# A change to a kernel

A Trainium2 kernel in raw Bass. Each change is traced through the code before it is run; then its result is given, and at the end why.

## The inputs

From the reference program:

~~~python
kernel_name = 'mk_decoder_preln_d2_seqx_r8_7674d2'
~~~

The reference program's inputs, by name, type and shape:

~~~text
x: float32 [16, 64, 256]
ctx_2048: float32 [16, 64, 256]
pos_BxS2: int32 [16, 64]
itok_BxS_4096_4607: int32 [16, 64]
mask_BxS2_ik0: int32 [16, 64]
L0_attn_Wqkv_w: float32 [768, 256]
L0_attn_Wqkv_b: float32 [768]
L0_attn_out_w: float32 [256, 256]
L0_attn_out_b: float32 [256]
L0_xattn_Wq: float32 [256, 256]
L0_xattn_bq: float32 [256]
L0_xattn_Wk: float32 [256, 256]
L0_xattn_bk: float32 [256]
L0_xattn_Wv: float32 [256, 256]
L0_xattn_bv: float32 [256]
L0_xattn_Wo: float32 [256, 256]
L0_xattn_bo: float32 [256]
L0_xattn_ln_gamma: float32 [256]
L0_xattn_ln_beta: float32 [256]
L0_xattn_residual_scale: float32 []
L0_ffn_norm_w: float32 [256]
L0_ffn_gate_w: float32 [32, 256]
L0_ffn_w13: float32 [32, 256, 256]
L0_ffn_w2: float32 [32, 128, 256]
L0_ffn_shared_gate_w: float32 [256, 128]
L0_ffn_shared_up_w: float32 [256, 128]
L0_ffn_shared_down_w: float32 [128, 256]
L1_attn_w_qkv: float32 [768, 256]
L1_attn_w_o: float32 [256, 256]
L1_xattn_Wq: float32 [2048, 256]
L1_xattn_Wk: float32 [512, 256]
L1_xattn_Wv: float32 [512, 256]
L1_xattn_Wo: float32 [256, 2048]
L1_xattn_q_norm_w: float32 [128]
L1_xattn_k_norm_w: float32 [128]
L1_ffn_gate_w: float32 [64, 256]
L1_ffn_gu_w: float32 [64, 128, 256]
L1_ffn_dp_w: float32 [64, 256, 64]
L1_ffn_sh_gate_w: float32 [64, 256]
L1_ffn_sh_up_w: float32 [64, 256]
L1_ffn_sh_down_w: float32 [256, 64]
L1_ffn_sh_gate1_w: float32 [1, 256]
~~~

## The kernel

This version passes the check below. Parts that the changes do not touch are left out, as marked.

~~~python
import numpy as np
import concourse.bass as bass
from concourse import mybir
from contextlib import ExitStack
F32 = mybir.dt.float32
F16 = mybir.dt.float16
I32 = mybir.dt.int32
U32 = mybir.dt.uint32
ALU = mybir.AluOpType
ACT = mybir.ActivationFunctionType
AX = mybir.AxisListType
P = 128
B, S, D = 16, 64, 256
NT = B * S // P
# ... lines 15 to 48 left out
def skewed(eng, early, mixed, late):
# ... lines 50 to 56 left out
    late(NT - 1, 1)
def there(n, count=NT):
    return type(n) is not int or 0 <= n < count
def attention16(nc, C, tag, kind, w, ahead=None):
# ... lines 61 to 63 left out
    with m.stack:
# ... lines 65 to 93 left out
        (var_ok, rstd_ok, hn_ok, turned, hT_ok, qk_ok, q_out, k_out, v_ok, v_out, s_ok, s_out,
         exp_ok, pt_ok, pt_out, o_ok, o_out, ct_ok, ct_out, proj_ok, zeroed, dve_step, dve_d,
         dvar_ok, drstd_ok, x_step, r_step, l_step, cs_ok, m_free, dn_ok, pool_step) = m.sems(tag, "var_ok rstd_ok hn_ok turned hT_ok qk_ok q_out k_out"
                                 " v_ok v_out s_ok s_out exp_ok pt_ok pt_out o_ok o_out ct_ok ct_out proj_ok"
# ... lines 98 to 141 left out
        def _(act):
            def h_out(n, u):
                act.wait_ge(turned, n + 1)
                act.activation(hT[:, u, :, :], p_tp[:, 0:DC, :], ACT.Copy).then_inc(hT_ok, 1)
# ... lines 146 to 154 left out
            def exps(n, u):
                act.wait_ge(s_out, n + 1)
                act.activation(sc[:, u, :, :], sc[:, u, :, :], ACT.Exp, scale=QSCALE).then_inc(exp_ok, 1)
            def pt_copy(n, u):
                act.wait_ge(pt_ok, n + 1)
                act.activation(PT[:, u, :, :], p_tp, ACT.Copy).then_inc(pt_out, 1)
# ... lines 161 to 164 left out
            def early(n, u):
                h_out(0, 0)
                q_copy(0, 0)
                h_out(1, 1)
                exps(0, 0)
            def mixed(n, u, n1, u1):
                q_copy(n1, u1)
                if not cross:
                    pt_copy(n, u)
                ct_copy(n, u)
                if there(n + 2):
                    h_out(n + 2, u)
                exps(n1, u1)
            def late(n, u):
                if not cross:
                    pt_copy(n, u)
                ct_copy(n, u)
            skewed(act, early, mixed, late)
        @block.tensor
        def _(pe):
# ... lines 185 to 222 left out
            def turn_probs(n, u):
                pe.wait_ge(exp_ok, n + 1)
                for pr in range(NP):
                    ins = pe.transpose(p_tp[:, pr, :], sc[:, u, 2 * pr:2 * pr + 2, :].rearrange("p a k -> p (a k)"), ident[:, :])
                ins.then_inc(pt_ok, 1)
            def pv(n, u):
                pe.wait_ge(exp_ok if cross else pt_out, n + 1)
                pe.wait_ge(v_out, n + 1)
                E = sc[:, u, :, :].rearrange("p (a c) k -> p a (c k)", c=2)
                for pr in range(NP):
                    lhs = E[:, pr, :] if cross else PT[:, u, pr, :]
                    ins = pe.matmul(p_o[:, pr // 4, 2 * OW * (pr % 4):2 * OW * (pr % 4 + 1)], lhs,
                                    V2[:, u, pr, :, :].rearrange("p b c -> p (b c)"), start=True, stop=True)
                ins.then_inc(o_ok, 1)
            def turn_ctx(n, u):
                pe.wait_ge(o_out, n + 1)
# ... lines 239 to 241 left out
            def project(n, u):
                pe.wait_ge(ct_out, n + 1)
                for c in range(DC):
                    ins = pe.matmul(p_m[:, 0:D], cT[:, u, c, :], wo[:, c, :], start=(c == 0), stop=(c == DC - 1))
                ins.then_inc(proj_ok, 1)
# ... lines 247 to 254 left out
            def mixed(n, u, n1, u1):
                qk(n1, u1)
                if not cross:
                    turn_probs(n, u)
                if type(n) is int and n == 0:
# ... lines 260 to 262 left out
                values(n1, u1)
                pv(n, u)
                scores(n1, u1)
                pe.wait_ge(v_out, n1 + 1)
                turn_ctx(n, u)
                if there(n + 2):
                    turn(n + 2, u)
                project(n, u)
            def late(n, u):
                if not cross:
                    turn_probs(n, u)
                pv(n, u)
                pe.wait_ge(m_free, n)
                turn_ctx(n, u)
                project(n, u)
            skewed(pe, early, mixed, late)
        @block.vector
        def _(dve):
# ... lines 281 to 300 left out
            def v_copy(n, u):
                dve.wait_ge(v_ok, n + 1)
                for b in range(2):
                    for par in range(2):
                        src = p_m[S * b:S * b + S, 0:D].rearrange("p (n a d) -> p n a d", a=2, d=HD)[:, :, par, :]
                        dst = V2[64 * par:64 * par + 64, u, :, b, par * (HD + 1):par * (HD + 1) + HD]
                        if causal:
                            ins = dve.tensor_copy(dst, src)
                        else:
                            bias = bv[S * b:S * b + S, :].rearrange("p (n a d) -> p n a d", a=2, d=HD)[:, :, par, :]
                            ins = dve.tensor_tensor(dst, src, bias, ALU.add)
                ins.then_inc(v_out, 1)
# ... lines 313 to 329 left out
            def o_norm(n, u):
# ... lines 331 to 355 left out
                ins.then_inc(o_out, 1)
            def residual(n, u):
                xt = x[:, bass.ds(n, 1), :].rearrange("p a d -> p (a d)")
                dve.wait_ge(proj_ok, n + 1)
                if causal:
                    dve.tensor_tensor(xt, xt, p_m[:, 0:D], ALU.add).then_inc(m_free, 1)
                elif biased:
                    dve.tensor_tensor(dl[:, u, :], p_m[:, 0:D], bo[:, :], ALU.add).then_inc(m_free, 1)
                    dve.wait_ge(m_free, n + 1)
                    dve.tensor_tensor(xt, xt, dl[:, u, :], ALU.add)
                else:
                    dve.tensor_tensor(dl[:, u, :], p_m[:, 0:D], bo[:, :], ALU.add).then_inc(m_free, 1)
                    dve.wait_ge(m_free, n + 1)
                    dve.tensor_scalar(dl[:, u, :], dl[:, u, :], C["rs"][:, 0:1], None, ALU.mult)
                    dve.drain()
                    dve.bn_stats(dst[:, :], dl[:, u, :])
                    dve.drain()
                    dve.bn_aggr(dmv[:, 0:2], dst[:, :]).then_inc(l_step, 1)
                    dve.wait_ge(l_step, n + 1)
                    dve.tensor_scalar(dmv[:, 2:3], dmv[:, 1:2], 1e-5, None, ALU.add).then_inc(dvar_ok, 1)
                    dve.wait_ge(drstd_ok, n + 1)
                    dve.tensor_scalar(dl[:, u, :], dl[:, u, :], dmv[:, 0:1], dmv[:, 3:4], ALU.subtract, ALU.mult).then_inc(dn_ok, 1)
            dve.wait_ge(loaded, nload)
            dve.wait_ge(zeroed, 3)
            def early(n, u):
# ... lines 381 to 385 left out
                v_copy(0, 0)
                soft(0, 0)
            def mixed(n, u, n1, u1):
                if there(n + 2):
                    norm_a(n + 2, u)
                k_mask(n1, u1)
                v_copy(n1, u1)
                o_norm(n, u)
                if there(n + 2):
                    norm_b(n + 2, u)
                soft(n1, u1)
                residual(n, u)
            def late(n, u):
                o_norm(n, u)
                residual(n, u)
            skewed(dve, early, mixed, late)
# ... lines 402 to 405 left out
XH, KVH, XD = 16, 4, 128
XSCALE = float(1.0 / np.sqrt(np.float32(XD)))
RH = XD // 2
KEYS = 2 * S
NTAB = B + NT
# ... lines 411 to 416 left out
def rope_tables(nc, C, a):
    m = Store(nc)
    with m.stack:
# ... lines 420 to 424 left out
        turns = m.sb("turns", [P, NTAB, RH])
# ... lines 426 to 428 left out
        with nc.Block() as block:
# ... lines 430 to 435 left out
            def _(dve):
# ... lines 437 to 444 left out
                for k in range(2):
                    then(dve.tensor_scalar(turns[:, :, :], ang[:, :, :], 1.0 / TWO_PI, 0.25 * k, ALU.mult, ALU.add))
                    then(dve.tensor_scalar(turns[:, :, :], turns[:, :, :], ROUND, None, ALU.add))
                    then(dve.tensor_scalar(turns[:, :, :], turns[:, :, :], -ROUND, None, ALU.add))
                    then(dve.scalar_tensor_tensor(red[:, k, :, :], turns[:, :, :], -PI_A, ang[:, :, :], ALU.mult, ALU.add))
                    then(dve.scalar_tensor_tensor(red[:, k, :, :], turns[:, :, :], -PI_B, red[:, k, :, :], ALU.mult, ALU.add))
                    then(dve.scalar_tensor_tensor(red[:, k, :, :], turns[:, :, :], -PI_C, red[:, k, :, :], ALU.mult, ALU.add))
# ... lines 452 to 454 left out
                for which, r in ((0, slice(0, B)), (1, slice(B, NTAB))):
                    n = r.stop - r.start
                    for half in range(2):
                        mine, other = slice(RH * half, RH * half + RH), slice(RH * (1 - half), RH * (1 - half) + RH)
                        dve.tensor_tensor(tc[:, r, mine], red[:, 1, r, :], bcast(nw[:, which, mine], 1, n), ALU.mult)
                        last = dve.scalar_tensor_tensor(ts[:, r, mine], red[:, 0, r, :], 2.0 * half - 1.0,
                                                        bcast(nw[:, which, other], 1, n), ALU.mult, ALU.mult)
                last.then_inc(step, 1)
                dve.wait_ge(step, done[0] + 1)
            @block.scalar
            def _(act):
                act.wait_ge(step, 18)
                act.activation(red[:, :, :, :], red[:, :, :, :], ACT.Sin).then_inc(trig, 1)
                act.wait_ge(trig, 1)
def attention128(nc, C, w):
    x, ident, neghalf, ctxT = C["x"], C["ident"], C["neghalf"], C["ctxT"]
    tc, ts = C["tab_c"], C["tab_s"]
    m = Store(nc)
    NSQ = XH + 2 * KVH
    with m.stack:
        sb, ps = m.sb, m.ps
        wq, wk, wv, wo, loaded = (w[k] for k in ("wq", "wk", "wv", "wo", "loaded"))
        st = sb("xst", [P, 2, 6])
        mv = sb("xmv", [P, 2, 4])
        hn = sb("xhn", [P, 2, D])
        kv = sb("xkv", [P, 2, DC, 2, KEYS])
        qr = sb("xqr", [P, NSQ, XD])
        t2 = sb("xt2", [P, 2, 4, XD])
        sq = sb("xsq", [P, 2, 4, XD])
        ss = sb("xss", [P, NSQ])
        sv = sb("xsv", [P, NSQ])
        sr = sb("xsr", [P, NSQ])
        V = sb("xV", [P, 2, 2, KVH, XD])
        QT = sb("xQT", [P, 2, XH, S])
        KT = sb("xKT", [P, 2 * KVH, KEYS])
        hT = sb("xhT", [P, 2, DC, P])
        E = sb("xE", [P, XH, KEYS])
        mx = sb("xmx", [P, XH])
        nb = sb("xnb", [P, XH])
        sm = sb("xsm", [P, XH])
        rc = sb("xrc", [P, XH])
        PT = sb("xPT", [P, 2, 4, P])
        OT = sb("xOT", [P, XH, 2, S])
        p_r = [ps(f"xpr{i}", [P, 4, XD]) for i in range(2)]
        p_t = [ps(f"xpt{i}", [P, 4, P]) for i in range(2)]
        p_s = [ps(f"xps{i}", [P, 4, KEYS]) for i in range(2)]
        p_o = [ps(f"xpo{i}", [P, 512]) for i in range(2)]
        (stat_ok, var_ok, rstd_ok, hn_ok, ctx_ok, r_ok, sq_ok, rope_ok, v_out, add_ok, ms_ok, sr_ok, ss_ok,
# ... lines 503 to 511 stand in the diff
            def root(n, u):
# ... lines 513 to 519 stand in the diff
                    ins = pool.tensor_copy(kv[:, u, c, :, S:KEYS], hT[:, u, c, :].rearrange("p (b k) -> p b k", b=2))
                ins.then_inc(ctx_ok, 1)
            def add(n, k):
                pool.wait_ge(rope_ok, n * 6 + k + 1)
                blk = qr[:, 4 * k:4 * k + 4, :]
                pool.tensor_tensor(blk, blk, t2[:, k % 2, :, :], ALU.add).then_inc(add_ok, 1)
            def rms_root(n, part):
                pool.wait_ge(ms_ok, n * 2 + part + 1)
                c = RMS[part]
                pool.tensor_tensor(sr[:, c], sv[:, c], neghalf[:, 0:1].to_broadcast([P, c.stop - c.start]), ALU.pow).then_inc(sr_ok, 1)
            def step(n1, u1):
                for k in range(4):
                    add(n1, k)
                rms_root(n1, 0)
                add(n1, 4)
                if type(n1) is not int or 1 <= n1 < NT - 1:
                    root(n1 + 1, 1 - u1)
                add(n1, 5)
                rms_root(n1, 1)
                if there(n1 + 1):
                    context(n1 + 1, 1 - u1)
            root(0, 0)
            root(1, 1)
            context(0, 0)
            step(0, 0)
            step(1, 1)
            with pool.Fori(0, (NT - 4) // 2) as i:
                step(i * 2 + 2, 0)
                step(i * 2 + 3, 1)
            step(NT - 2, 0)
            step(NT - 1, 1)
        @block.scalar
        def _(act):
            def turned(j, dst, src):
                act.wait_ge(t_ok, j + 1)
                act.activation(dst, src, ACT.Copy).then_inc(t_out, 1)
            def h_out(n, u, j, bank):
                turned(j, hT[:, u, :, :], p_t[bank][:, 0:DC, :])
            def qk_out(j, i, bank):
                if i < 4:
                    dst = QT[:, :, 4 * i:4 * i + 4, :]
                    turned(j, dst.rearrange("p b h q -> p h b q"), p_t[bank][:, :, :].rearrange("p h (b q) -> p h b q", b=2))
                else:
                    turned(j, KT[:, 4 * (i - 4):4 * (i - 4) + 4, :], p_t[bank][:, :, :])
            def square(n, k):
                act.wait_ge(r_ok, n * 8 + k + 1)
                act.activation(sq[:, SQI[k] % 2, :, :], p_r[k % 2][:, :, :], ACT.Square).then_inc(sq_ok, 1)
            def v_copy(n, u, k):
                act.wait_ge(r_ok, n * 8 + k + 1)
                act.activation(V[:, u, (k - 5) // 2, :, :], p_r[k % 2][:, :, :], ACT.Copy).then_inc(v_out, 1)
            def exps(n, k):
                act.wait_ge(nb_ok, n * 4 + k + 1)
                for i in range(4):
                    c = 4 * k + i
                    ins = act.activation(E[:, c, :], p_s[k % 2][:, i, :], ACT.Exp, bias=nb[:, c:c + 1], scale=XSCALE,
                                         accum_out=sm[:, c:c + 1])
                ins.then_inc(exp_ok, 1)
            def pt_copy(n, k, j, bank):
                turned(j, PT[:, k % 2, :, :], p_t[bank][:, :, :])
            def o_copy(n, u, k):
                act.wait_ge(o_ok, n * 4 + k + 1)
                act.activation(OT[:, 8 * (k % 2):8 * (k % 2) + 8, k // 2, :],
                               p_o[(u + k) % 2][:, :].rearrange("p (h q) -> p h q", q=S), ACT.Copy).then_inc(o_out, 1)
            def early(n, u):
                h_out(0, 0, 0, 0)
                h_out(1, 1, 1, 1)
                for k in (0, 1, 2, 3, 4):
                    square(0, k)
# ... lines 588 to 637 stand in the diff
        @block.tensor
        def _(pe):
            def turn_h(n, u, j, bank):
                pe.wait_ge(hn_ok, n + 1)
                for c in range(DC):
                    ins = pe.transpose(p_t[bank][:, c, :], hn[:, u, P * c:P * c + P], ident[:, :])
                ins.then_inc(t_ok, 1)
            def fill(n, u, k, first=False):
                freed = {0: (rope_ok, n * 6), 1: (v_out, n * 2), 2: (rope_ok, n * 6 + 1), 3: (rope_ok, n * 6 + 2),
                         4: (rope_ok, n * 6 + 3), 5: (rope_ok, n * 6 + 4), 6: (rope_ok, n * 6 + 5), 7: (v_out, n * 2 + 1)}
                pe.wait_ge(*freed[k])
                for c in range(DC):
                    if k < 4:
                        lhs, rhs = hT[:, u, c, :], wq[:, c, 512 * k:512 * k + 512]
                    else:
                        lhs, rhs = kv[:, u, c, (k - 4) // 2, :], (wk, wv)[k % 2][:, c, :]
                    ins = pe.matmul(p_r[k % 2][:, :, :].rearrange("p h d -> p (h d)"), lhs, rhs, start=(c == 0), stop=(c == DC - 1))
                ins.then_inc(r_ok, 1)
            def scores(n, k):
                b, half = k // 2, k % 2
                pe.wait_ge(exp_ok, n * 4 + max(k - 1, 0))
                for i in range(4):
                    h = 8 * half + 2 * i
                    ins = pe.matmul(p_s[k % 2][:, i, :], QT[:, b, h:h + 2, :].rearrange("p h q -> p (h q)"),
                                    KT[:, KVH * b + h // 4, :], start=True, stop=True)
                ins.then_inc(s_ok, 1)
            def turn_probs(n, k, j, bank):
                pe.wait_ge(e_ok, n * 4 + k + 1)
                pe.wait_ge(t_out, j - 1)
                for i in range(4):
                    ins = pe.transpose(p_t[bank][:, i, :], E[:, 4 * k + i, :], ident[:, :])
                ins.then_inc(t_ok, 1)
            def pv(n, u, k, j):
                pe.wait_ge(t_out, j + 1)
                if k == 1:
                    pe.wait_ge(x_ok, n)
                else:
                    pe.wait_ge(o_out, n * 4 + max(k - 1, 0))
                if k == 0:
                    pe.wait_ge(v_out, n * 2 + 2)
                for g in range(2):
# ... lines 679 to 692 stand in the diff
                for c in range(4):
                    ins = pe.transpose(p_t[bank][:, c, :], qr[:, 4 * i + c, :], ident[:, :])
                ins.then_inc(t_ok, 1)
            pe.wait_ge(loaded, 64)
            def early(n, u):
                turn_h(0, 0, 0, 0)
                turn_h(1, 1, 1, 1)
                pe.wait_ge(t_out, 1)
                for k in range(8):
# ... lines 702 to 760 stand in the diff
            def tile_of(n):
                return x[:, bass.ds(n, 1), :].rearrange("p a d -> p (a d)")
            def norm_a(n, u):
                dve.bn_stats(st[:, u, :], tile_of(n))
                dve.drain()
                dve.bn_aggr(mv[:, u, 0:2], st[:, u, :]).then_inc(stat_ok, 1)
                dve.wait_ge(stat_ok, n + 1)
                dve.tensor_scalar(mv[:, u, 2:3], mv[:, u, 1:2], 1e-5, None, ALU.add).then_inc(var_ok, 1)
            def norm_b(n, u):
                dve.wait_ge(rstd_ok, n + 1)
                dve.tensor_scalar(hn[:, u, :], tile_of(n), mv[:, u, 0:1], mv[:, u, 3:4], ALU.subtract, ALU.mult).then_inc(hn_ok, 1)
            def rope(n, i):
                k = RING[i]
                src, blk = p_r[k % 2], qr[:, 4 * i:4 * i + 4, :]
                row = n + B if i < 4 else n * 2 + (i - 4)
                dve.wait_ge(sq_ok, n * 6 + i + 1)
                if type(n) is not int or n * 6 + i > 1:
                    dve.wait_ge(add_ok, n * 6 + i - 1)
                cosw = tc[:, bass.ds(row, 1), :].rearrange("p a d -> p (a d)")
                sinw = ts[:, bass.ds(row, 1), :].rearrange("p a d -> p (a d)")
                dve.tensor_reduce(ss[:, 4 * i:4 * i + 4], sq[:, i % 2, :, :], AX.X, ALU.add).then_inc(ss_ok, 1)
                dve.tensor_tensor(blk, src[:, :, :], bcast(cosw, 1, 4), ALU.mult)
                for half in range(2):
                    mine, other = slice(RH * half, RH * half + RH), slice(RH * (1 - half), RH * (1 - half) + RH)
                    ins = dve.tensor_tensor(t2[:, i % 2, :, mine], src[:, :, other], bcast(sinw[:, mine], 1, 4), ALU.mult)
                ins.then_inc(rope_ok, 1)
            def mean_square(n, part):
                dve.wait_ge(ss_ok, n * 6 + (4, 6)[part])
                dve.tensor_scalar(sv[:, RMS[part]], ss[:, RMS[part]], 1.0 / XD, 1e-6, ALU.mult, ALU.add).then_inc(ms_ok, 1)
            def scale(n, i):
                dve.wait_ge(sr_ok, n * 2 + i // 4 + 1)
                dve.wait_ge(add_ok, n * 6 + i + 1)
                blk = qr[:, 4 * i:4 * i + 4, :]
                dve.tensor_tensor(blk, blk, bcast(sr[:, 4 * i:4 * i + 4], 2, XD), ALU.mult).then_inc(scaled, 1)
            def maxes(n, k):
                c = slice(4 * k, 4 * k + 4)
                dve.wait_ge(s_ok, n * 4 + k + 1)
                dve.tensor_reduce(mx[:, c], p_s[k % 2][:, :, :], AX.X, ALU.max).then_inc(max_ok, 1)
                dve.wait_ge(max_ok, n * 4 + k + 1)
                dve.tensor_scalar(nb[:, c], mx[:, c], -XSCALE, None, ALU.mult).then_inc(nb_ok, 1)
            def normalise(n, k):
                c = slice(4 * k, 4 * k + 4)
                dve.wait_ge(exp_ok, n * 4 + k + 1)
                dve.reciprocal(rc[:, c], sm[:, c]).then_inc(rc_ok, 1)
                dve.wait_ge(rc_ok, n * 4 + k + 1)
                dve.tensor_tensor(E[:, c, :], E[:, c, :], bcast(rc[:, c], 2, KEYS), ALU.mult).then_inc(e_ok, 1)
            def residual(n, u):
                dve.wait_ge(proj_ok, n + 1)
                dve.tensor_tensor(tile_of(n), tile_of(n), p_o[u][:, 0:D], ALU.add).then_inc(x_ok, 1)
            def early(n, u):
                norm_a(0, 0)
                norm_b(0, 0)
                norm_a(1, 1)
                norm_b(1, 1)
                for i in range(4):
                    rope(0, i)
                mean_square(0, 0)
                rope(0, 4)
                rope(0, 5)
                mean_square(0, 1)
                for i in range(6):
# ... lines 822 to 853 stand in the diff
                maxes(n, 3)
                normalise(n, 2)
                normalise(n, 3)
                residual(n, u)
            skewed(dve, early, mixed, late)
SQI = {0: 0, 1: 1, 2: 2, 3: 3, 4: 4, 6: 5}
RING = (0, 1, 2, 3, 4, 6)
RMS = (slice(0, XH), slice(XH, XH + 2 * KVH))
E1, K1, I1 = 64, 8, 64
NPAIR = E1 // 2 + 1
WROWS = 2 * NPAIR
CH = 512
NCH = B * S // CH
H_UP, W_UP = 32.0, 64.0
PASSES = ((0, 0), (1, 0), (0, 1))
def moe_dense(nc, C, a):
    x, ident, neghalf = C["x"], C["ident"], C["neghalf"]
    m = Store(nc)
    wt_dram = nc.dram_tensor("wt_dram", [WROWS, B * S], F32, kind="Internal").ap()
    with m.stack:
        hs = m.sb("m1hs", [P, 2, DC, B * S], F16)
        r = Store(nc)
        with r.stack:
            gate = r.sb("m1gate", [P, DC, E1 + 1])
            st = r.sb("m1st", [P, 2, 6])
            mv = r.sb("m1mv", [P, 2, 4])
            hn = r.sb("m1hn", [P, 2, D])
            hT = r.sb("m1hT", [P, 2, DC, P])
            lg = r.sb("m1lg", [P, E1 + 1])
            top = r.sb("m1top", [P, 8])
            nb = r.sb("m1nb", [P, 1])
            ex = r.sb("m1ex", [P, E1 + 1])
            sm = r.sb("m1sm", [P, 2])
            rc = r.sb("m1rc", [P, 2])
            W = r.sb("m1W", [P, 2, WROWS])
            WT = r.sb("m1WT", [WROWS, B * S])
            p_t = [r.ps(f"m1pt{i}", [P, DC, P]) for i in range(2)]
            p_l = [r.ps(f"m1pl{i}", [P, 512]) for i in range(2)]
            p_w = [r.ps(f"m1pw{i}", [P, 512]) for i in range(2)]
            (loaded, stat_ok, var_ok, rstd_ok, hn_ok, t_ok, hT_ok, hi_ok, lo_ok, l_ok, top_ok, nb_ok, ex_ok,
             step, rc_ok, W_ok, w_ok, WT_ok, stored) = r.sems(
                "m1", "loaded stat_ok var_ok rstd_ok hn_ok t_ok hT_ok hi_ok lo_ok l_ok top_ok nb_ok ex_ok"
                      " step rc_ok W_ok w_ok WT_ok stored")
            with nc.Block() as block:
                @block.sync
                def _(sp):
                    moved(sp, loaded, [(gate[:, :, :], a["m1_gate"])])
                    sp.wait_ge(WT_ok, NT)
# ... lines 902 to 910 left out
                def _(act):
                    def inputs(n, u):
                        act.wait_ge(t_ok, n + 1)
                        act.activation(hT[:, u, :, :], p_t[u][:, :, :], ACT.Copy).then_inc(hT_ok, 1)
                        act.activation(hs[:, 0, :, bass.ds(n * P, P)], p_t[u][:, :, :], ACT.Copy, scale=H_UP).then_inc(hi_ok, 1)
                    def weights(n, u):
                        act.wait_ge(nb_ok, n + 1)
                        act.activation(ex[:, 0:E1], lg[:, 0:E1], ACT.Exp, bias=nb[:, 0:1])
                        act.activation(ex[:, E1:E1 + 1], lg[:, E1:E1 + 1], ACT.Exp, scale=-1.0).then_inc(ex_ok, 1)
# ... lines 920 to 925 left out
                    def mixed(n, u, n1, u1):
                        inputs(n1, u1)
                        out(n, u)
                        weights(n1, u1)
                    skewed(act, early, mixed, out)
                @block.tensor
                def _(pe):
                    def turn(n, u):
                        pe.wait_ge(hn_ok, n + 1)
                        pe.wait_ge(lo_ok, n - 1 if type(n) is not int else max(n - 1, 0))
# ... lines 936 to 951 left out
                    def mixed(n, u, n1, u1):
                        route(n1, u1)
                        if there(n + 2):
# ... lines 955 to 958 left out
                def _(dve):
# ... lines 960 to 997 left out
                    def mixed(n, u, n1, u1):
                        if there(n + 2):
                            norm(n + 2, u)
                        low(n1, u1)
                        weights(n1, u1)
# ... lines 1003 to 1005 left out
        with e.stack:
# ... lines 1007 to 1030 left out
            with nc.Block() as block:
                @block.sync
                def _(sp):
                    def load(p, u, first, last):
                        if not first and not (type(p) is int and p < NR):
                            sp.wait_ge(prep_ok, p - 1)
                        sp.dma_start(raw[:, u, :], a["m1_w"][bass.ds(p, 1), :, :].rearrange("a p n -> p (a n)")).then_inc(w_in[u], 16)
                        if not first and not (type(p) is int and p < NR):
# ... lines 1039 to 1055 left out
                def _(act):
                    def high(p, u, early=False):
# ... lines 1058 to 1060 left out
                        act.activation(ws[:, u, 0, :], raw[:, u, :], ACT.Copy, scale=W_UP)
                        act.activation(raw[:, u, :], raw[:, u, :], ACT.Copy, scale=W_UP).then_inc(hi_ok, 1)
                    def silu(j, q):
                        act.wait_ge(g_ok, j + 1)
                        act.activation(sg[:, q, :], p_g[q][:, :], ACT.Silu, scale=1.0 / (H_UP * W_UP)).then_inc(silu_ok, 1)
# ... lines 1066 to 1080 left out
                    for c in range(DC):
                        for q in range(NCH):
                            act.wait_ge(y_ok, 2 * NPAIR)
                            ins = act.activation(yT[:, c, CH * q:CH * q + CH], p_y[c][q][:, :], ACT.Copy, scale=1.0 / W_UP)
# ... lines 1085 to 1087 left out
                def _(pe):
                    def hidden(p, u, q, first=False):
                        j = p * 2 + q
                        pe.wait_ge(prep_ok, p + 1)
                        if not (type(p) is int and p == 0):
# ... lines 1093 to 1172 left out
def moe_slots(nc, C, a):
# ... lines 1174 to 1176 left out
    with m.stack:
# ... lines 1178 to 1183 left out
        with r.stack:
# ... lines 1185 to 1215 left out
            with nc.Block() as block:
# ... lines 1217 to 1242 left out
                def _(act):
# ... lines 1244 to 1246 left out
                    def inputs(n, u):
                        act.wait_ge(t_ok, n + 1)
                        act.activation(hT[:, u, :, :], p_t[u][:, :, :], ACT.Copy).then_inc(hT_ok, 1)
                        act.activation(hs[:, 0, :, bass.ds(n * P, P)], p_t[u][:, :, :], ACT.Copy, scale=H_UP).then_inc(hi_ok, 1)
# ... lines 1251 to 1255 left out
                    def tile(n, u):
                        inputs(n, u)
                        if type(n) is not int:
# ... lines 1259 to 1292 left out
                def _(dve):
# ... lines 1294 to 1348 left out
                    def tile(n, u):
                        low(n, u)
                        if type(n) is not int:
# ... lines 1352 to 1357 left out
        with e.stack:
# ... lines 1359 to 1394 left out
            def has(k):
                return type(k) is not int or 0 <= k < E0
            with nc.Block() as block:
                @block.sync
                def _(sp):
                    def load_x(k, u):
                        if type(k) is not int or k >= 2:
                            sp.wait_ge(xt_ok, k - 1)
                        sp.dma_start(xg[:, u, :, :], slots_in[bass.ds(k * CAP, CAP), :].rearrange("(s p) d -> p s d", p=P)).then_inc(xin[u], 16)
                    def load_g(k, u):
                        if type(k) is not int or k >= 2:
                            sp.wait_ge(gl_ok, k - 1)
                        sp.dma_start(rg[:, u, :], a["m0_wgu"][bass.ds(k, 1), :, :].rearrange("a p n -> p (a n)")).then_inc(gin[u], 16)
                    def load_d(k, u):
                        if type(k) is not int or k >= 2:
# ... lines 1410 to 1427 left out
                    def period(k, u):
                        if type(k) is not int or k >= 1:
# ... lines 1430 to 1459 left out
                def _(act):
                    act.wait_ge(sin, 16)
                    act.activation(ws[:, 0, :], rs_[:, :], ACT.Copy, scale=W_UP)
                    act.activation(rs_[:, :], rs_[:, :], ACT.Copy, scale=W_UP).then_inc(sh_ok, 1)
                    for q in range(NCH):
                        act.wait_ge(su_ok, q + 1)
                        act.activation(ssg[:, q, :], p_s[0][:, :], ACT.Silu, scale=1.0 / (H_UP * W_UP)).then_inc(ssilu_ok, 1)
                        act.wait_ge(sact_ok, q + 1)
                        act.activation(sap[:, q, 0, :], sac[:, q, :], ACT.Copy).then_inc(sah_ok, 1)
                    def x_high(k, u):
                        act.wait_ge(xt_ok, k + 1)
                        act.activation(xs[:, u, 0, :, :], p_x[u][:, :, :], ACT.Copy, scale=H_UP).then_inc(xh_ok, 1)
                    def silu(k, u):
                        act.wait_ge(gu_ok, k + 1)
                        act.activation(sg[:, u, :], p_h[u][:, 0, :], ACT.Silu, scale=1.0 / (H_UP * W_UP)).then_inc(silu_ok, 1)
# ... lines 1475 to 1477 left out
                    def y_out(k, u):
                        act.wait_ge(y_ok, k + 1)
                        if type(k) is not int or k >= 2:
                            act.wait_ge(stored[u], (k - u) * 8)
                        act.activation(yo[:, u, :, :], p_y[u][:, :, :], ACT.Copy, scale=1.0 / W_UP).then_inc(yo_ok, 1)
# ... lines 1483 to 1494 left out
                def _(pe):
# ... lines 1496 to 1516 left out
                    def turn(k, u):
                        pe.wait_ge(xin[u], (k - u) * 8 + 16)
                        if type(k) is not int or k >= 2:
# ... lines 1520 to 1524 left out
                    def hidden(k, u):
                        pe.wait_ge(xl_ok, k + 1)
                        pe.wait_ge(gl_ok, k + 1)
                        if type(k) is not int or k >= 2:
# ... lines 1529 to 1537 left out
                    def down(k, u):
                        pe.wait_ge(al_ok, k + 1)
                        pe.wait_ge(dl_ok, k + 1)
                        if type(k) is not int or k >= 2:
# ... lines 1542 to 1560 left out
                def _(dve):
                    def high_g(k, u):
                        dve.wait_ge(gin[u], (k - u) * 8 + 16)
                        if type(k) is not int or k >= 2:
# ... lines 1565 to 1567 left out
                    def high_d(k, u):
                        dve.wait_ge(din[u], (k - u) * 8 + 16)
                        if type(k) is not int or k >= 2:
# ... lines 1571 to 1630 left out
def decoder(nc, a, out):
    g = Store(nc, last=True)
    with g.stack:
# ... lines 1634 to 1654 left out
        w_x = {"wq": g.sb("xwq", [P, DC, XH * XD]), "wk": g.sb("xwk", [P, DC, KVH * XD]),
               "wv": g.sb("xwv", [P, DC, KVH * XD]), "wo": g.sb("xwo", [P, XH, D])}
# ... lines 1657 to 1771 left out
~~~

## The check

Each version is built for the chip and then run in the instruction-level simulator with its race detector on. The run must end, and the outputs must be finite and agree with the reference within bounds. A version can fail by a data race, a semaphore race, a deadlock, NaN or inf, wrong values, a read of memory that it has not written, or a refusal by the build. The simulator fills memory that was never written with NaN and refuses most reads of bytes that still belong to an earlier tile.

## Change 1, to the kernel above

~~~diff
--- before.py
+++ after.py
@@ -503,9 +503,16 @@
          scaled, t_ok, t_out, s_ok, max_ok, nb_ok, exp_ok, rc_ok, e_ok, o_ok, o_out, proj_ok, x_ok) = m.sems(
             "x", "stat_ok var_ok rstd_ok hn_ok ctx_ok r_ok sq_ok rope_ok v_out add_ok ms_ok sr_ok ss_ok"
                  " scaled t_ok t_out s_ok max_ok nb_ok exp_ok rc_ok e_ok o_ok o_out proj_ok x_ok")
-        FIRST_T, STEP_T, QK_T = 8, 11, 4
-        def t_base(n1):
-            return (n1 - 1) * STEP_T + FIRST_T
+        FIRST_T, STEP_T = 6, 11
+        T_K, T_P, T_Q, T_H = (0, 1), (2, 3, 4, 6), (5, 7, 8, 10), 9
+        def turns(n, u):
+            base = n * STEP_T + FIRST_T
+            if type(n) is int and n == NT - 1:
+                base -= 1
+                return base, lambda k: (base + k) % 2
+            return base, lambda k: (u + k) % 2
+        def t_q(n, i):
+            return T_Q[i] - (i == 3 and not there(n + 2))
         block = m.stack.enter_context(nc.Block())
         @block.gpsimd
         def _(pool):
@@ -513,7 +520,7 @@
                 pool.wait_ge(var_ok, n + 1)
                 pool.tensor_tensor(mv[:, u, 3:4], mv[:, u, 2:3], neghalf[:, 0:1], ALU.pow).then_inc(rstd_ok, 1)
             def context(n, u):
-                pool.wait_ge(t_out, n + 1 if type(n) is int and n < 2 else t_base(n - 1) + QK_T + 1)
+                pool.wait_ge(t_out, n + 1 if type(n) is int and n < 2 else (n - 2) * STEP_T + FIRST_T + T_H + 1)
                 for c in range(DC):
                     pool.tensor_copy(kv[:, u, c, :, 0:S], ctxT[:, c, bass.ds(n * P, P)].rearrange("p (b k) -> p b k", b=2))
                 for c in range(DC):
@@ -588,50 +595,52 @@
                 v_copy(0, 0, 5)
                 square(0, 6)
                 v_copy(0, 0, 7)
-                for i in range(6):
+                for i in range(4):
                     qk_out(2 + i, i, i % 2)
             def mixed(n, u, n1, u1):
-                base = t_base(n1)
-                bank = lambda k: (u + k) % 2
+                base, bank = turns(n, u)
                 square(n1, 0)
+                qk_out(base + T_K[0], 4, bank(T_K[0]))
                 square(n1, 1)
+                qk_out(base + T_K[1], 5, bank(T_K[1]))
+                square(n1, 2)
                 exps(n, 0)
-                square(n1, 2)
+                square(n1, 3)
                 exps(n, 1)
-                square(n1, 3)
                 square(n1, 4)
-                pt_copy(n, 0, base, bank(0))
-                pt_copy(n, 1, base + 1, bank(1))
+                pt_copy(n, 0, base + T_P[0], bank(T_P[0]))
                 v_copy(n1, u1, 5)
+                pt_copy(n, 1, base + T_P[1], bank(T_P[1]))
+                o_copy(n, u, 0)
+                exps(n, 2)
+                o_copy(n, u, 1)
+                square(n1, 6)
+                exps(n, 3)
+                pt_copy(n, 2, base + T_P[2], bank(T_P[2]))
+                qk_out(base + T_Q[0], 0, bank(T_Q[0]))
+                v_copy(n1, u1, 7)
+                pt_copy(n, 3, base + T_P[3], bank(T_P[3]))
+                qk_out(base + T_Q[1], 1, bank(T_Q[1]))
+                o_copy(n, u, 2)
+                qk_out(base + T_Q[2], 2, bank(T_Q[2]))
+                if there(n + 2):
+                    h_out(n + 2, u, base + T_H, bank(T_H))
+                o_copy(n, u, 3)
+                qk_out(base + t_q(n, 3), 3, bank(t_q(n, 3)))
+            def late(n, u):
+                base, bank = turns(n, u)
+                qk_out(base, 4, bank(0))
+                qk_out(base + 1, 5, bank(1))
+                exps(n, 0)
+                exps(n, 1)
+                pt_copy(n, 0, base + 2, bank(2))
+                pt_copy(n, 1, base + 3, bank(3))
                 o_copy(n, u, 0)
                 exps(n, 2)
                 o_copy(n, u, 1)
                 exps(n, 3)
-                square(n1, 6)
-                pt_copy(n, 2, base + 2, bank(2))
-                v_copy(n1, u1, 7)
-                pt_copy(n, 3, base + 3, bank(3))
-                o_copy(n, u, 2)
-                q0 = QK_T
-                if there(n + 2):
-                    h_out(n + 2, u, base + q0, bank(q0))
-                    q0 += 1
-                o_copy(n, u, 3)
-                for i in range(6):
-                    qk_out(base + q0 + i, i, bank(q0 + i))
-            def late(n, u):
-                base = t_base(NT) - 1
-                bank = lambda k: (base + k) % 2
-                exps(n, 0)
-                exps(n, 1)
-                pt_copy(n, 0, base, bank(0))
-                pt_copy(n, 1, base + 1, bank(1))
-                o_copy(n, u, 0)
-                exps(n, 2)
-                o_copy(n, u, 1)
-                exps(n, 3)
-                pt_copy(n, 2, base + 2, bank(2))
-                pt_copy(n, 3, base + 3, bank(3))
+                pt_copy(n, 2, base + 4, bank(4))
+                pt_copy(n, 3, base + 5, bank(5))
                 o_copy(n, u, 2)
                 o_copy(n, u, 3)
             skewed(act, early, mixed, late)
@@ -679,14 +688,14 @@
                     ins = pe.matmul(p_o[(u + k) % 2][:, 256 * g:256 * g + 256], V[:, u, k // 2, 2 * (k % 2) + g, :],
                                     PT[:, k % 2, 2 * g:2 * g + 2, :].rearrange("p i q -> p (i q)"), start=True, stop=True)
                 ins.then_inc(o_ok, 1)
-            def project(n, u, between=None):
-                pe.wait_ge(o_out, n * 4 + 4)
-                for h in range(XH):
+            def project(n, u, quarter):
+                if quarter == 0:
+                    pe.wait_ge(o_out, n * 4 + 4)
+                for h in range(4 * quarter, 4 * quarter + 4):
                     ins = pe.matmul(p_o[u][:, 0:D], OT[:, h, :, :].rearrange("p b q -> p (b q)"), wo[:, h, :],
                                     start=(h == 0), stop=(h == XH - 1))
-                    if between and h % 4 == 3 and h < XH - 1:
-                        between(h // 4)
-                ins.then_inc(proj_ok, 1)
+                if quarter == 3:
+                    ins.then_inc(proj_ok, 1)
             def turn_qk(n, i, j, bank):
                 pe.wait_ge(scaled, n * 6 + i + 1)
                 pe.wait_ge(t_out, j - 1)
@@ -702,59 +711,69 @@
                     if k == 4:
                         pe.wait_ge(ctx_ok, 1)
                     fill(0, 0, k)
-                for i in range(6):
+                for i in range(4):
                     turn_qk(0, i, 2 + i, i % 2)
             def mixed(n, u, n1, u1):
-                base = t_base(n1)
-                bank = lambda k: (u + k) % 2
+                base, bank = turns(n, u)
+                def project_before(quarter):
+                    if there(n - 1):
+                        project(n - 1, 1 - u, quarter)
                 fill(n1, u1, 0)
-                pe.wait_ge(t_out, base)
+                turn_qk(n, 4, base + T_K[0], bank(T_K[0]))
+                project_before(0)
+                fill(n1, u1, 1)
+                turn_qk(n, 5, base + T_K[1], bank(T_K[1]))
+                project_before(1)
+                pe.wait_ge(t_out, base + 2)
                 scores(n, 0)
-                fill(n1, u1, 1)
+                fill(n1, u1, 2)
                 scores(n, 1)
-                fill(n1, u1, 2)
+                project_before(2)
                 fill(n1, u1, 3)
+                project_before(3)
                 pe.wait_ge(ctx_ok, n1 + 1)
                 fill(n1, u1, 4)
-                turn_probs(n, 0, base, bank(0))
-                turn_probs(n, 1, base + 1, bank(1))
+                turn_probs(n, 0, base + T_P[0], bank(T_P[0]))
                 fill(n1, u1, 5)
-                pv(n, u, 0, base)
+                turn_probs(n, 1, base + T_P[1], bank(T_P[1]))
+                pv(n, u, 0, base + T_P[0])
                 scores(n, 2)
-                pv(n, u, 1, base + 1)
+                pv(n, u, 1, base + T_P[1])
                 scores(n, 3)
                 fill(n1, u1, 6)
-                turn_probs(n, 2, base + 2, bank(2))
+                turn_probs(n, 2, base + T_P[2], bank(T_P[2]))
+                turn_qk(n1, 0, base + T_Q[0], bank(T_Q[0]))
                 fill(n1, u1, 7)
-                turn_probs(n, 3, base + 3, bank(3))
-                pv(n, u, 2, base + 2)
-                q0 = QK_T
+                turn_probs(n, 3, base + T_P[3], bank(T_P[3]))
+                turn_qk(n1, 1, base + T_Q[1], bank(T_Q[1]))
+                pv(n, u, 2, base + T_P[2])
+                turn_qk(n1, 2, base + T_Q[2], bank(T_Q[2]))
                 if there(n + 2):
-                    pe.wait_ge(t_out, base + q0 - 1)
-                    turn_h(n + 2, u, base + q0, bank(q0))
-                    q0 += 1
-                pv(n, u, 3, base + 3)
-                turn_qk(n1, 0, base + q0, bank(q0))
-                project(n, u, lambda k: turn_qk(n1, k + 1, base + q0 + k + 1, bank(q0 + k + 1)))
-                for i in (4, 5):
-                    turn_qk(n1, i, base + q0 + i, bank(q0 + i))
+                    pe.wait_ge(t_out, base + T_H - 1)
+                    turn_h(n + 2, u, base + T_H, bank(T_H))
+                pv(n, u, 3, base + T_P[3])
+                turn_qk(n1, 3, base + t_q(n, 3), bank(t_q(n, 3)))
             def late(n, u):
-                base = t_base(NT) - 1
-                bank = lambda k: (base + k) % 2
-                pe.wait_ge(t_out, base)
+                base, bank = turns(n, u)
+                turn_qk(n, 4, base, bank(0))
+                turn_qk(n, 5, base + 1, bank(1))
+                for quarter in range(4):
+                    project(n - 1, 1 - u, quarter)
+                pe.wait_ge(t_out, base + 2)
                 scores(n, 0)
                 scores(n, 1)
-                turn_probs(n, 0, base, bank(0))
-                turn_probs(n, 1, base + 1, bank(1))
-                pv(n, u, 0, base)
+                turn_probs(n, 0, base + 2, bank(2))
+                turn_probs(n, 1, base + 3, bank(3))
+                pv(n, u, 0, base + 2)
                 scores(n, 2)
-                pv(n, u, 1, base + 1)
+                pv(n, u, 1, base + 3)
                 scores(n, 3)
-                turn_probs(n, 2, base + 2, bank(2))
-                turn_probs(n, 3, base + 3, bank(3))
-                pv(n, u, 2, base + 2)
-                pv(n, u, 3, base + 3)
-                project(n, u)
+                turn_probs(n, 2, base + 4, bank(4))
+                turn_probs(n, 3, base + 5, bank(5))
+                pv(n, u, 2, base + 4)
+                pv(n, u, 3, base + 5)
+                for quarter in range(4):
+                    project(n, u, quarter)
             skewed(pe, early, mixed, late)
         @block.vector
         def _(dve):
@@ -822,32 +841,35 @@
                     scale(0, i)
             def mixed(n, u, n1, u1):
                 rope(n1, 0)
+                rope(n1, 1)
                 maxes(n, 0)
-                rope(n1, 1)
+                rope(n1, 2)
                 maxes(n, 1)
-                rope(n1, 2)
                 normalise(n, 0)
                 rope(n1, 3)
+                mean_square(n1, 0)
                 normalise(n, 1)
-                mean_square(n1, 0)
+                if there(n - 1):
+                    residual(n - 1, 1 - u)
                 rope(n1, 4)
-                maxes(n, 2)
                 if there(n + 2):
                     norm_a(n + 2, u)
+                maxes(n, 2)
+                scale(n1, 0)
                 maxes(n, 3)
                 normalise(n, 2)
-                scale(n1, 0)
+                rope(n1, 5)
+                mean_square(n1, 1)
+                normalise(n, 3)
+                scale(n1, 1)
                 if there(n + 2):
                     norm_b(n + 2, u)
-                rope(n1, 5)
-                normalise(n, 3)
-                mean_square(n1, 1)
-                for i in range(1, 6):
+                for i in range(2, 6):
                     scale(n1, i)
-                residual(n, u)
             def late(n, u):
                 maxes(n, 0)
                 maxes(n, 1)
+                residual(n - 1, 1 - u)
                 normalise(n, 0)
                 normalise(n, 1)
                 maxes(n, 2)
~~~

### Trace

1. Hunks in order.
   - Header: `STEP_T` stays 11, `FIRST_T` becomes 6. Slots per tile are `T_K` (0,1), `T_P` (2,3,4,6), `T_Q` (5,7,8,10), `T_H` 9. They index `t_ok`/`t_out` and the banks `p_t`.
   - `context`: its wait on `t_out` changes; touches `hT`, `kv`.
   - ACT: the K turns of tile n move to the start of `mixed(n)`, the Q turns of n1 interleave with the probabilities, and `h_out` becomes slot 9. Touches `QT`, `KT`, `hT`, `PT`.
   - PE `project`: split in quarters; touches `p_o`, `OT`, `proj_ok`.
   - PE `early`/`mixed`/`late`: same reorder, with `project(n - 1)` inside `mixed(n)`.
   - DVE: `maxes`, `rope`, `scale` reordered, and `residual(n - 1)` delayed by one tile.

2. Turn numbering. Early uses j = 0, 1 for h and 2..5 for Q of tile 0, so tile 0's base is 6. Tile 1 has base 17, tile 6 has 72. Tile 6 has no h, `t_q(6, 3)` is 9, so ten turns are used and late starts at 82. `turns(7, 1)` gives 6+77-1 = 82. Bank: (6+11n+k)%2 equals (u+k)%2, and late is k%2 with an even base. PE and ACT both issue slots 0,1,2,3,4,5,6,7,8,9,10. The numbering closes.

3. Are the `p_t` banks safe? `turn_qk` and `turn_probs` wait `t_out >= j - 1`, so turn j-2, the last user of the bank, is copied out. `turn_h` has `pe.wait_ge(t_out, base + T_H - 1)`, the same rule. Closed.

4. `QT`, `KT`. `scores(n, 0)` follows `pe.wait_ge(t_out, base + 2)`, which covers Q of tile n (up to base-1) and both K turns. Overwrite of `QT` by n1: `turn_qk(n1, 0)` stands after `scores(n, 3)` on PE, and ACT waits for its `t_ok`; the Trainium skill's TensorE page has matmuls complete in program order. `KT` is rewritten only behind `turn_qk(n, 4)`, after `scores(n-1, 3)`. Closed.

5. `qr` is single. Can `rope(n1, 4)` overwrite K before `turn_qk(n, 4)` read it? It waits for `square(n1, 4)`, which waits for `fill(n1, 4)`, issued on PE after `turn_qk(n, 4)` and `turn_qk(n, 5)`. For `rope(n1, 0)` the chain is `fill(n1, 0)`, after `turn_qk(n, 3)`. Closed.

6. `hT` of the next tile. `h_out(n + 2)` is slot 9 of `mixed(n)`. Its first reader is `fill(n1, u1, 0)` at the head of `mixed(n+1)`, where that n1 is n+2: `lhs, rhs = hT[:, u, c, :], ...`. What holds that fill until ACT has written `hT`?
   - Tile 2: `turn_h(2)` is j = 15, in `mixed(0)`. ACT's copy brings `t_out` to 16.
   - PE then issues `pv(0, 0, 3, 12)`, which waits `t_out >= 13` and `o_out >= 2`.
   - Then `turn_qk(1, 3, 16, ...)` waits `scaled >= 10` and `t_out >= 15`. A value of 15 means turns 0..14 are copied out; turn 15, the h copy, need not be.
   - Then `mixed(1)` starts with `fill(2, 0, 0)`, whose only wait is `(rope_ok, n * 6)` = 12.
   - Only afterwards comes `turn_qk(1, 4, 17, ...)` with `t_out >= 16`, the first PE wait that covers the copy.

7. Do the other waits order it indirectly?
   - `rope_ok >= 12` means `rope(1, 5)` finished. It depends on `square(1, 6)`, which ACT issues before `h_out(2, ...)`.
   - `scaled >= 10` means `scale(1, 3)`, which depends on `rms_root(1, 0)` and `add(1, 3)` on the pool. Both stand before `context(2, 0)`, the pool's wait for turn 15.
   - On DVE ahead of that scale are `norm_b(2)` and `normalise(0, 3)`; the latter needs `exps(0, 3)`, which ACT also issues before `h_out`. `norm_b` feeds `turn_h` and does not wait for its copy.
   - `pe.wait_ge(ctx_ok, n1 + 1)` would cover it, but stands before fill 4.

   So no chain leads from the ACT write of `hT[:, 0]` to the PE reads in `fill(2, 0, 0)`.

8. Did the old order have the wait? There h was slot 4 and slots up to 10 followed; the last `turn_qk` waited through slot 8, so h was covered before the next `fill(n1, u1, 0)`. Moving h to slot 9 with one turn behind it loses that cover. First trip: `fill(1, 1, 0)` in `mixed(0)` uses turn 1, covered by `turn_qk(0, 3, 5)` waiting for 4. So the hole begins with tile 2. For tile 7, h is j = 61+9 = 70, `turn_qk(6, 3)` waits for 70, and 71 is needed. The hole recurs for every later tile.

9. `p_o`. `project(n - 1)` writes `p_o[1 - u]` after `o_out >= 4n`. `pv(n, u, 1)` rewrites that bank after `x_ok >= n`, that is after `residual(n - 1)`. `OT` is rewritten by `o_copy(n, u, 0)`, after `o_ok` of a pv issued behind all four quarters. Accumulation across quarters has `start` only at h = 0, and the interleaved fills, turns and scores write other PSUM tensors. Closed.

10. A cycle? `residual(n - 1)` on DVE needs `project` quarter 3, which stands behind `fill(n1, 3)`, needing `rope(n1, 1)`, earlier on DVE. `maxes(n, 1)` needs `scores(n, 1)`, before `fill(n1, 3)`. `fill(n1, 4)` needs `rope(n1, 2)` and `ctx_ok`, from the previous step. `turn_probs(n, 1)` needs `normalise(n, 1)`, before the residual. `fill(n1, 6)` needs `rope(n1, 4)`, whose square comes from `fill(n1, 4)`. `root(n1 + 1)` needs `norm_a`, before `rope(n1, 5)`, whose add the pool takes next. No cycle is seen; the order inside `skewed` is left out, but its callbacks name n and n1 as traced.

11. `context(2)` waits `t_out >= 16`, exactly the h copy. The `kv` half it overwrites was read by tile 0's fills, before `turn_h(2)` on PE. Closed.

12. Weighing. One fault stands: `fill(n1, u1, 0)` reads `hT[:, u1]` while ACT's `h_out` may still be writing it. It is unordered on every schedule, from tile 2 on. The race detector reports unordered accesses even where timing happens to be kind, so a data race on `hT` is forecast ahead of any wrong value.

Verdict before the run: it fails with a data race (chance of passing: 4 in 100).

### Result

The version failed with a data race.

~~~text
RaceCondition: Single-core race (core 0)
READ(xhT) without proper synchronization with prior op WRITE(xhT) which is Activation instruction #354, but this READ is only synchronized with Activation instructions through #353.
Prior Instruction I-4378 : ACT Activation wait:S[x_t_ok]>=16 out=[dt.float32@xhT_set:[[512, 128], [1, 256]]] in=[dt.float32@xpt1_set:[[512, 128], [1, 256]], 0, 1, 0] func=ActivationFunctionType.Copy  update:S[x_t_out]++1
Current Instruction I-5002 :  PE Matmult wait:S[x_rope_ok]>=R[PE_tmp_4999] out=[dt.float32@xpr0_set:[[512, 128], [1, 512]]] in=[dt.float32@xwq_set:[[4096, 128], [1, 512]], dt.float32@xhT_set:[[512, 128], [1, 128]]] start_tensor_calc=True stop_tensor_calc=False tile_size=(128, 128) tile_position=(0, 0) 
~~~

## Trying a fix

Step 6 of the trace found this fault. Activation I-4378, waiting `x_t_ok` >= 16, is the copy of turn 15; PE I-5002, waiting only on `x_rope_ok`, is `fill(2, 0, 0)`. The repair can make PE wait for `t_out` >= `base - 1` before `fill(n1, u1, 0)`, which counts slot 9 of the previous trip.

~~~diff
--- before.py
+++ after.py
@@ -719,4 +719,5 @@
                     if there(n - 1):
                         project(n - 1, 1 - u, quarter)
+                pe.wait_ge(t_out, base - 1)
                 fill(n1, u1, 0)
                 turn_qk(n, 4, base + T_K[0], bank(T_K[0]))
~~~

For `mixed(1)` the wait is 16, and for `mixed(6)` it is 71, exactly past turns 15 and 70. At tile 0 it is 5, within early's six turns. ACT issues the awaited copy before `o_copy(n, u, 3)`, and it needs only PE work already issued, so no cycle arises. The uncounted slot 10 increment follows the counted ones on ACT. The remaining risk is a second race hidden by the first; the recounted buffers show none. Chance of passing: 91 in 100.

The patched version passed the check.

The pass confirms, in the simulator, that the added wait removes the race and brings no deadlock; the patched version was not run on a chip. The patch cures the fault and keeps the new turn order. `fill(n1, u1, 0)` gives up its overlap with the h copy, which the dependence requires. At tile 0 the wait for 5 also asks for turn 4's copy, which that fill does not need. The printed lines show no other read that lacks such a wait.

## Why change 1 failed

With no barrier between the two, a read of what another engine wrote is safe only when a semaphore wait, direct or through a chain of waits, orders it after that write. The rule comes from the code's semaphores and the message. The Trainium skill's architecture page says engines run in parallel, ordered only by semaphores, and calls unsynchronised access a real hazard. Before the change, the later Q and K turns' bank waits covered the h copy. A chip could read stale `hT`; how often was not measured.

The trace in hindsight. Step 6 decided it, and step 7 rightly ruled out indirect cover through `rope_ok`, `scaled` and the pool. Step 10 rested partly on the left-out `skewed`, as it said; the patched version's pass settles its deadlock doubt in the simulator. That version's pass also raises no complaint against steps 3, 4, 5, 9 and 11, but it carries the added PE wait, and no run tested those steps apart. The fault in tiles after 2 follows from arithmetic; the message shows only the first.

To carry over. When numbered turns that share one counting semaphore are reordered, recheck each copied buffer's first reader: a bank-reuse wait of `j - 1` leaves the immediately preceding copy uncovered, so a copy moved next to last needs another wait before its first reader, unless a chain through other semaphores already orders it.
